# A change to a kernel

A Trainium2 kernel in Tile. Each change is traced through the code before it is run; then its result is given, and at the end why.

## The inputs

From the reference program:

~~~python
kernel_name = 'mk_gnn_ffn_d1_gnn_r8_0ffe34'
~~~

The reference program's inputs, by name, type and shape:

~~~text
x: float32 [6250, 256]
src: int32 [100000]
dst: int32 [100000]
L0_gnn_W: float32 [256, 256]
L0_gnn_att_src: float32 [8, 32]
L0_gnn_att_dst: float32 [8, 32]
L0_gnn_bias: float32 [256]
L0_gnn_ln_scale: float32 [256]
L0_gnn_ln_bias: float32 [256]
L0_ffn_W_gat: float32 [256, 16]
L0_ffn_att_src: float32 [4, 4]
L0_ffn_att_dst: float32 [4, 4]
L0_ffn_b_gat: float32 [16]
L0_ffn_ln_gamma: float32 [16]
L0_ffn_ln_beta: float32 [16]
L0_ffn_W1: float32 [4, 256, 512]
L0_ffn_b1: float32 [4, 512]
L0_ffn_W2: float32 [4, 512, 256]
L0_ffn_b2: float32 [4, 256]
L0_ffn_edge_index: int32 [2, 131072]
~~~

## The kernel

This version passes the check below. Parts that the changes do not touch are left out, as marked.

~~~python
import math
from contextlib import ExitStack
import concourse.bass as bass
import concourse.tile as tile
from concourse import mybir
from concourse._compat import with_exitstack
from concourse.masks import make_identity
F32 = mybir.dt.float32
F16 = mybir.dt.float16
BF = mybir.dt.bfloat16
I32 = mybir.dt.int32
I16 = mybir.dt.int16
AF = mybir.ActivationFunctionType
OP = mybir.AluOpType
AX = mybir.AxisListType
P = 128
N = 6250
NT = 49
D = 256
BIG = 1.0e30
OOB = 1048576.0
EPS = 1e-5
WS = 256.0
TB = 7
HOLD = 44
ZP = 3
KP = 35
KM = 2
KT = 1
BT = 3, 8, 12, 13, 13
NS = 20
YA = 4
XD = 0
XB = 7
YG = 5
SB = 3
NB = 4
NBB = 3
YBB = 5
LE = 3
SF = 16
LP = 6
LB = 0
PST = 1
GP = 7
ZLAG = 2
FAR = 64
S0 = 80
SG = 20
RG = 30
EG = 2, 0
EF = 1, 0
def raw(t, off, ap):
    return bass.AP(tensor=t.tensor, offset=t.offset + off, ap=ap)
def ioff(ap):
    return bass.IndirectOffsetOnAxis(ap=ap, axis=0)
class Phase:
    def __init__(self, name, nch, heads, ch, ends, cut=None, split=False):
# ... lines 59 to 67 left out
        self.split = split
        self.cut = nch if cut is None else cut
        self.groups, self.tiles = [], []
        for lo, hi in ((0, self.cut), (self.cut, nch)):
            c0 = lo
            while c0 < hi:
                n = self.g if hi - c0 > ends[0] * self.g else self.g // 2 if hi - c0 > ends[1] * self.g else self.g // 4
                n = min(n - c0 % n, hi - c0)
                self.groups.append((c0, n))
                c0 += n
            n = ((hi - lo - 1) % 127 + 32) // 32 * 32 - 1 if hi - lo > 127 else hi - lo
            while lo < hi:
                self.tiles.append((lo, min(n, hi - lo)))
                lo += n
                n = 127
        self.q7 = len(self.tiles)
        self.nm = sum(c0 < self.cut for c0, _ in self.tiles)
class K:
    def __init__(self, ctx, tc, a, out):
        self.ctx, self.tc, self.nc, self.a, self.out = ctx, tc, tc.nc, a, out
        self.const = ctx.enter_context(tc.tile_pool(name="const", bufs=1))
        self.dram = ctx.enter_context(tc.tile_pool(name="dram", bufs=1, space=bass.MemoryType.DRAM))
        self.misc = ctx.enter_context(tc.tile_pool(name="misc", bufs=3, space=bass.MemoryType.PSUM))
    def ps(self, name="m"):
        return self.misc.tile([P, 512], F32, tag="misc", name=name)
    def constants(self):
        nc, c = self.nc, self.const
        nc.scalar.preload_act_table_set("natural_log_exp_and_others")
        self.ident = c.tile([P, P], F32, name="ident")
        make_identity(nc, self.ident)
        self.iota = c.tile([P, P], F32, name="iota")
        nc.gpsimd.iota(self.iota, pattern=[[1, P]], base=0, channel_multiplier=0,
                       allow_small_or_imprecise_dtypes=True)
        self.iota_b = c.tile([P, P], BF, name="iota_b")
        nc.vector.tensor_copy(self.iota_b, self.iota)
        self.diff = diff = self.ec.tile([P, P], F32, name="diff")
        nc.gpsimd.iota(diff, pattern=[[1, P]], base=0, channel_multiplier=-1,
                       allow_small_or_imprecise_dtypes=True)
        self.sd = self.ec.tile([P, 2, P], BF, name="sd")
        self.su = self.ec.tile([P, 2, P], F32, name="su")
        for t, i, v in ((self.sd, 0, 1), (self.sd, 1, 1 - P), (self.su, 0, -1), (self.su, 1, P - 1)):
            nc.vector.tensor_scalar(t[:, i, :], diff, float(v), None, op0=OP.is_equal)
        self.node = c.tile([P, 2, NT], F32, name="node")
        nc.gpsimd.iota(self.node, pattern=[[FAR * P, 2], [P, NT]], base=0, channel_multiplier=1,
                       allow_small_or_imprecise_dtypes=True)
        self.iota16 = self.ec.tile([P, SB * P], I16, name="iota16")
        nc.gpsimd.iota(self.iota16, pattern=[[1, SB * P]], base=0, channel_multiplier=0)
        self.crow = self.ec.tile([8, P], F32, name="crows")
        nc.gpsimd.iota(self.crow, pattern=[[P, P]], base=-P, channel_multiplier=P * P,
                       allow_small_or_imprecise_dtypes=True)
        self.plus = c.tile([P, 1], F32, name="plus1")
        nc.vector.memset(self.plus, 1.0)
        self.none = c.tile([P, 1], F32, name="minus1")
        nc.vector.memset(self.none, -1.0)
    def expander(self, ph, tmp):
        nc = self.nc
        w = P * ph.h
        t = tmp.tile([P, P, ph.h], F32, tag="S0", name=f"expf{ph.n}")
        nc.gpsimd.iota(t, pattern=[[1, P], [0, ph.h]], base=0, channel_multiplier=-1,
                       allow_small_or_imprecise_dtypes=True)
        ph.exp = ph.pool.tile([P, w], BF, name=f"exp{ph.n}")
        nc.vector.tensor_scalar(ph.exp, t.rearrange("p a b -> p (a b)"), 0.0, None, op0=OP.is_equal)
    def structure(self, ph, dstf, srcf, tmp):
        nc, c, q = self.nc, self.const, ph.q
        n = ph.n
        if ph.split:
            ph.start = self.starts_matmul(ph, dstf, tmp)
        else:
            ph.start = self.starts_gather(ph, dstf, tmp)
        iota_q = self.iota[:, None, :].to_broadcast([P, q, P])
        iss = tmp.tile([P, q, P], F32, tag="S5", name=f"iss{n}")
        nc.vector.tensor_tensor(iss[:, :, 1:], dstf[:, :, 1:], dstf[:, :, : P - 1], op=OP.not_equal)
        nc.vector.memset(iss[:, :, 0:1], 1.0)
        ph.pen = ph.pool.tile([P, q, P + 1], BF, name=f"pen{n}")
# ... lines 142 to 144 left out
        seg = tmp.tile([P, q, P], F32, tag="S1", name=f"seg{n}")
        for i in range(q):
            nc.vector.tensor_tensor_scan(seg[:, i, :], iss[:, i, :], iss[:, i, :], 0.0, OP.max, OP.max)
        if ph.split:
            ph.segT = ph.pool.tile([P, q * P], BF, name=f"segT{n}")
        ph.srcT = ph.pool.tile([P, q * P], I32, name=f"srcT{n}")
        for src, dst in ((srcf, ph.srcT),) + (((seg, ph.segT),) if ph.split else ()):
            for i0 in range(0, q, 4):
                m = min(4, q - i0)
                pt = self.psr.tile([P, 512], F32, tag="srt", name="trn")
# ... lines 155 to 158 left out
        cols = tmp.tile([P, 3, q], F32, tag="cols", name=f"cols{n}")
# ... lines 160 to 162 left out
        ph.hidx = ph.pool.tile([P, q], I32, name=f"hidx{n}")
        nc.vector.tensor_scalar(ph.hidx, dstf[:, :, 0], float(N - 1), None, op0=OP.min)
        st, pn = ph.start(0)
        ph.ne = c.tile([P, NT], F32, name=f"ne{n}")
        nc.vector.tensor_tensor(ph.ne, pn[:, :NT], st[:, :NT], op=OP.is_gt)
        ph.aidx = c.tile([P, NT], I32, name=f"aidx{n}")
        nc.vector.tensor_tensor(ph.aidx, st[:, :NT], ph.ne, op=OP.mult)
        ph.used = c.tile([P, 1], I32, name=f"used{n}")
        nc.vector.tensor_copy(ph.used, st[:, NT - 1:NT])
        nc.vector.scalar_tensor_tensor(st[:, :NT], ph.ne, -OOB, st[:, :NT], op0=OP.mult, op1=OP.add)
        ph.zidx = ph.pool.tile([P, NT], I32, name=f"zidx{n}")
        nc.vector.tensor_scalar(ph.zidx, st[:, :NT], OOB, None, op0=OP.add)
        if ph.split:
            st, pn = ph.start(1)
            ph.mult = c.tile([P, NT], F32, name=f"mult{n}")
# ... lines 178 to 180 left out
    def squares(self, ph, tmp):
        nc, q, n = self.nc, ph.q, ph.n
        ph.SQ = self.dram.tile([5, q * P * P], BF, name=f"SQ{n}")
        def parts(x, hi, lo, m, tag):
            i = tmp.tile(m, I32, tag=tag[0], name="sqi")
            j = tmp.tile(m, I32, tag=tag[1], name="sqj")
            nc.vector.tensor_tensor(i, x, x, op=OP.mult)
            nc.vector.tensor_single_scalar(j, i, P - 1, op=OP.bitwise_and)
            nc.scalar.copy(lo, j)
            nc.vector.tensor_single_scalar(i, i, 16383 - (P - 1), op=OP.bitwise_and)
            nc.scalar.copy(hi, i)
        rq = [tmp.tile([P, q, P], BF, tag=t, name=f"rq{n}") for t in ("S0", "S2", "S5", "efsrc")]
# ... lines 193 to 197 left out
        row = tmp.tile([1, 5, P], BF, tag="cnt", name=f"sqr{n}")
# ... lines 199 to 201 left out
        rd = self.dram.tile([5, P], BF, name=f"sqd{n}")
        nc.sync.dma_start(rd.rearrange("(o s) e -> o s e", o=1), row)
        ph.sqr = ph.pool.tile([5, P], BF, name=f"sqc{n}")
        nc.sync.dma_start(ph.sqr, rd)
    def starts_matmul(self, ph, dstf, tmp):
        nc, q, n = self.nc, ph.q, ph.n
        hl = tmp.tile([P, q, 2, P], BF, tag="S2", name=f"hl{n}")
        di = tmp.tile([P, q, P], I32, tag="S3", name=f"di{n}")
        d2 = tmp.tile([P, q, P], I32, tag="S4", name=f"dj{n}")
# ... lines 211 to 215 left out
        rd = tmp.tile([P, q, 2, P + 1], BF, tag="S0", name=f"rd{n}")
        nc.vector.memset(rd[:, :, 0, 0:1], 1.0)
        nc.vector.memset(rd[:, :, 1, 0:1], 0.0)
        for i in range(q):
            pr = self.psr.tile([P, 512], F32, tag="srt", name="prev")
# ... lines 221 to 228 left out
    def starts_gather(self, ph, dstf, tmp):
        nc, q, n = self.nc, ph.q, ph.n
        rows = self.dram.tile([q * P, P], F32, name=f"dst{n}")
        nc.sync.dma_start(rows.rearrange("(q p) e -> p q e", p=P), dstf)
        hi = tmp.tile([P, 2, q], I32, tag="c7", name=f"hi{n}")
        hb = tmp.tile([P, 2, q], BF, name=f"hb{n}")
# ... lines 235 to 238 left out
        ol = tmp.tile([P, q, P], BF, tag="S2", name=f"ol{n}")
        oh = tmp.tile([P, q, NT], BF, tag="S4", name=f"oh{n}")
# ... lines 241 to 243 left out
        ph_ = self.pst.tile([P, 512], F32, tag="pst", name="hist")
        for i in range(q):
            nc.tensor.matmul(ph_[:, :NT], lhsT=ol[:, i, :], rhs=oh[:, i, :], start=(i == 0), stop=(i == q - 1))
        hs = tmp.tile([P, 2, NT], F32, tag="none", name=f"hs{n}")
        nc.vector.tensor_copy(hs[:, 0, :], ph_[:, :NT])
        up = tmp.tile([P, 2, P], F32, tag="S0", name=f"up{n}")
        nc.vector.memset(up[:, 0, :], 1.0)
        nc.vector.tensor_scalar(up[:, 1, :], self.diff, 0.0, None, op0=OP.is_gt)
        pc = self.pst.tile([P, 512], F32, tag="pst", name="smaller")
        for j in range(2):
            nc.tensor.matmul(pc[:, j * NT:(j + 1) * NT], lhsT=up[:, j, :], rhs=hs[:, 0, :], start=True, stop=True)
        ct = tmp.tile([P, 2, NT], F32, tag="less", name=f"ct{n}")
# ... lines 256 to 260 left out
        ci = tmp.tile([P, NT], I32, tag="zh", name=f"ci{n}")
        nc.vector.tensor_copy(ci, ct[:, 1, :])
        st = tmp.tile([P, NT + 1], F32, tag="st", name=f"st{n}")
        nc.vector.memset(st[:, NT:], 0.0)
        cnt = tmp.tile([P, NT], F32, tag="cnt", name=f"cnt{n}")
        for k in range(NT):
            r = tmp.tile([P, P], F32, tag="ind", name="crows", bufs=16)
# ... lines 268 to 273 left out
    def successors(self, st):
        nc = self.nc
        pn = self.psr.tile([P, 512], F32, tag="srt", name="next")
        nc.tensor.matmul(pn[:, :NT], lhsT=self.su[:, 0, :], rhs=st[:, :NT], start=True, stop=False)
        nc.tensor.matmul(pn[:, :NT], lhsT=self.su[:, 1, :], rhs=st[:, 1:], start=False, stop=True)
        return pn
    def starts(self, ph, half, rd, dstf, tmp):
        nc, q, n = self.nc, ph.q, f"{ph.n}{half}"
        st = tmp.tile([P, NT + 1], F32, tag="st", name=f"st{n}")
        nc.vector.memset(st[:, NT:], 0.0)
        cnt = tmp.tile([P, NT], F32, tag="cnt", name=f"cnt{n}")
        for k0 in range(0, NT, SB):
            m = min(SB, NT - k0)
            ind = [tmp.tile([P, SB * P], BF, tag="ind", name=f"ind{n}", bufs=16) for _ in range(q)]
# ... lines 288 to 290 left out
            pr = (self.psr.tile([P, 512], F32, tag="srt", name="rows") if k0 // SB % 2 else
                  self.pst.tile([P, 512], F32, tag="pst", name="rows"))
# ... lines 293 to 298 left out
            for j in range(m):
                less = tmp.tile([P, P], F32, tag="less", name="less")
# ... lines 301 to 307 left out
    def chains(self, ph, cols, tmp):
        nc, c, q, n = self.nc, self.const, ph.q, ph.n
        L = q * P
        W = L + 4
        hd = self.dram.tile([3, W], F32, name=f"hd{n}")
        for i in range(3):
            nc.sync.dma_start(raw(hd, i * W + 2, [[1, P], [P, q]]), cols[:, i, :])
        padding = tmp.tile([1, 3, 2], F32, tag="padding", name=f"padding{n}")
# ... lines 316 to 319 left out
        h3 = tmp.tile([q, 3, P], F32, tag="S2", name=f"h3{n}")
        l3 = tmp.tile([q, 3, P], F32, tag="S3", name=f"l3{n}")
        sl = tmp.tile([q, 2, P], F32, tag="S4", name=f"sl{n}")
# ... lines 323 to 334 left out
        crow = tmp.tile([q, P], F32, tag="S5", name=f"crow{n}")
# ... lines 336 to 340 left out
        sd = self.dram.tile([q, 2, P], F32, name=f"sd{n}")
        nc.sync.dma_start(sd, sl)
        srow = [tmp.tile([1, L], F32, tag=f"S{i}", name=f"srow{i}{n}") for i in range(2)]
# ... lines 344 to 347 left out
        LP = ph.tiles[-1][0] + P + 1
        WP = max(LP, L) + 1
        hvd = self.dram.tile([3, WP], F32, name=f"hvd{n}")
# ... lines 351 to 353 left out
        none = tmp.tile([1, 3, WP - L], F32, tag="none", name=f"none{n}")
# ... lines 355 to 359 left out
        c7 = tmp.tile([P, 3, ph.q7], F32, tag="c7", name=f"c7{n}")
        hrow = tmp.tile([P, ph.q7, P], F32, tag="S0", name=f"hrow{n}")
        runs = []
        for i, (c0, _) in enumerate(ph.tiles):
            if runs and c0 == ph.tiles[i - 1][0] + 127:
                runs[-1][1] += 1
            else:
                runs.append([i, 1])
        for lo, m in runs:
            o = ph.tiles[lo][0]
# ... lines 370 to 382 left out
        ph.gidx = ph.pool.tile([P, ph.q7], I32, name=f"gidx{n}")
        ph.sidx = ph.pool.tile([P, ph.q7], I32, name=f"sidx{n}")
        nc.vector.tensor_copy(ph.gidx, c7[:, 1, :])
        nc.vector.tensor_copy(ph.sidx, c7[:, 2, :])
        hvr = tmp.tile([P, ph.q7], F32, tag="hvr", name=f"hvr{n}")
        nc.vector.scalar_tensor_tensor(hvr, c7[:, 0, :], 0.0, c7[:, 0, :], op0=OP.is_ge, op1=OP.add)
        nc.vector.tensor_scalar(hvr, hvr, 1.0, None, op0=OP.subtract)
        ph.L = ph.pool.tile([P, ph.q7, P], F32, name=f"L{n}")
        nc.vector.tensor_tensor(ph.L, hrow, hvr[:, :, None].to_broadcast([P, ph.q7, P]), op=OP.is_equal)
        ph.pc = ph.pool.tile([ph.h, ph.q7, P + 1], BF, name=f"pc{n}")
# ... lines 393 to 398 left out
    def zinit(self, ph, tmp):
        nc = self.nc
        rows = ph.nch * P
        ph.Z = self.dram.tile([rows, ph.h], F32, name=f"Z{ph.n}")
        ph.Zh = self.dram.tile([ph.q * P, ph.h], F32, name=f"Zh{ph.n}")
        ph.P = self.dram.tile([rows, ph.w2], F32, name=f"P{ph.n}")
        tot = rows * ph.h // P
        big = tmp.tile([P, 512], F32, tag="S4", name="bigneg")
# ... lines 407 to 411 left out
    def pinit(self, ph, tmp, anchors):
        nc = self.nc
        zc = tmp.tile([P, 512], F32, name="zeros")
        nc.vector.memset(zc, 0.0)
        tot = (ph.nch - ph.cut) * ph.w2
        zp = ph.P[ph.cut * P:, :].rearrange("(p a) w -> p (a w)", p=P)
        for i, o in enumerate(range(0, tot, 512)):
            m = min(512, tot - o)
            with self.tc.issue_after(anchors[i % len(anchors)][1]):
                nc.scalar.dma_start(zp[:, o:o + m], zc[:, :m])
    def zfill(self, ph, adst, ks, before):
        nc = self.nc
        for k in ks:
            s = nc.gpsimd.indirect_dma_start(
                out=ph.Z[:, :], out_offset=ioff(ph.zidx[:, k:k + 1]), in_=adst[:, k, :],
                in_offset=None, bounds_check=ph.nch * P - 1, oob_is_err=False)
            for o in before:
                self.tc.declare_no_dep(s.ins, o.ins, reason="rows of other nodes")
            before.append(s)
    def zheads(self, ph, adtab, tmp):
        nc = self.nc
        zh = tmp.tile([P, ph.q, ph.h], F32, tag="zh", name=f"zh{ph.n}")
        for i in range(ph.q):
            nc.gpsimd.indirect_dma_start(
                out=zh[:, i, :], out_offset=None, in_=adtab[:, :], in_offset=ioff(ph.hidx[:, i:i + 1]),
                bounds_check=N - 1, oob_is_err=False)
        nc.sync.dma_start(ph.Zh.rearrange("(q p) h -> p q h", p=P), zh)
    def group(self, ph, gi, table, gp, wp):
        nc, H, C, F = self.nc, ph.h, ph.c, ph.f
        c0, n = ph.groups[gi]
        R = n * H
        qi, cc = c0 // P, c0 % P
        hg = ph.g // 2
        ga = [gp.tile([P, hg, ph.w2], F32, tag="ga", name="ga") for _ in range(0, n, hg)]
        parts = [(x, i * hg, min(n - i * hg, hg)) for i, x in enumerate(ga)]
        for i in range(n):
            pool = nc.gpsimd.indirect_dma_start(
                out=ga[i // hg][:, i % hg, :ph.w1], out_offset=None, in_=table[:, :],
                in_offset=ioff(ph.srcT[:, c0 + i:c0 + i + 1]), bounds_check=N - 1, oob_is_err=False)
        zl = wp.tile([P, ph.g, H], F32, tag="zl", name="zl")
        nc.sync.dma_start(zl[1:, :n, :], ph.Z.rearrange("(c e) h -> e c h", e=P)[1:, c0:c0 + n, :])
        nc.sync.dma_start(zl[0:1, :n, :], ph.Zh.rearrange("(o c) h -> o c h", o=1)[:, c0:c0 + n, :])
        asr = wp.tile([P, ph.g, H], F32, tag="asr", name="asr")
# ... lines 455 to 457 left out
        if not ph.split:
            sq = wp.tile([5, ph.g * P], BF, tag="sq", name="sq")
# ... lines 460 to 466 left out
        pe = wp.tile([P, P + 1], F32, tag="pe", name="pe")
        act = nc.scalar.copy(pe[:R], pen)
        t = wp.tile([P, 4, P], F32, tag="t", name="t")
# ... lines 470 to 477 left out
        wm = wp.tile([P, 2, P], F32, tag="wm", name="wm")
# ... lines 479 to 487 left out
    def group_sums(self, ph, state, wp, rp, sub, per_bank, banks=(), first=None):
        nc, H, C, F = self.nc, ph.h, ph.c, ph.f
        c0, n, ga, sq = state
        for s0 in range(0, n, sub):
# ... lines 492 to 497 left out
            if ph.split:
                gb = wp.tile([P, 3, sub, ph.w2], BF, tag="gb", name="gb", bufs=32 // sub)
# ... lines 500 to 504 left out
            M = wp.tile([P, sub, P], BF if ph.split else F32, tag="M", name="M", bufs=32 // sub if ph.split else 2)
# ... lines 506 to 509 left out
            else:
                pd = self.md.tile([P, sub, P], F32, tag="md", name="md")
# ... lines 512 to 515 left out
            ob = wp.tile([P, sub, ph.w2], F32, tag="ob", name="ob", bufs=32 // sub if ph.split else 2)
            for b0 in range(0, m, per_bank):
                mb = min(per_bank, m - b0)
                turn = b0 // per_bank % (2 + len(banks))
                if turn < 2:
                    po = rp.tile([P, 512], F32, tag="po", name="po")
                else:
                    po = banks[turn - 2][0].tile([P, 512], F32, tag=banks[turn - 2][1], name="po")
# ... lines 524 to 532 left out
    def carry_rows(self, ph, q, prev, cp, end=None):
# ... lines 534 to 536 left out
        r0 = cp.tile([P, ph.w2], F32, tag="r0", name="r0")
# ... lines 538 to 545 left out
    def carry(self, ph, q, r0, cp):
# ... lines 547 to 549 left out
        m0 = cp.tile([H, 3, P], F32, tag="m0", name="m0")
# ... lines 551 to 558 left out
        sc = cp.tile([P, 2, H], F32, tag="sc", name="sc")
# ... lines 560 to 563 left out
        g = cp.tile([P, ph.w2], F32, tag="g", name="g")
# ... lines 565 to 567 left out
    def carry_gather(self, ph, q, cp):
        nc = self.nc
        rows = sum(ph.tiles[q]) * P
        ag = cp.tile([P, ph.w2], F32, tag="ag", name="ag")
        nc.gpsimd.indirect_dma_start(
            out=ag, out_offset=None, in_=ph.P[:rows, :], in_offset=ioff(ph.gidx[:, q:q + 1]),
            bounds_check=rows - 1, oob_is_err=False)
        return ag
    def carry_add(self, ph, g, ag, cp):
        nc, H = self.nc, ph.h
        e = cp.tile([P, 3, H], F32, tag="e", name="e")
        nc.vector.tensor_tensor(e[:, 0, :], ag[:, ph.w1:], g[:, ph.w1:], op=OP.max)
        nc.vector.tensor_tensor(e[:, 1, :], ag[:, ph.w1:], e[:, 0, :], op=OP.subtract)
        nc.vector.tensor_tensor(e[:, 2, :], g[:, ph.w1:], e[:, 0, :], op=OP.subtract)
        nc.scalar.activation(e[:, 1:, :], e[:, 1:, :], AF.Exp)
        gs = cp.tile([P, ph.w2], F32, tag="gs", name="gs")
        self.scale_rows(ph, ag, e[:, 1, :])
        self.scale_rows(ph, g, e[:, 2, :], gs)
        nc.vector.tensor_tensor(ag[:, :ph.w1], ag[:, :ph.w1], gs[:, :ph.w1], op=OP.add)
        nc.vector.tensor_copy(ag[:, ph.w1:], e[:, 0, :])
    def carry_put(self, ph, q, ag):
        rows = sum(ph.tiles[q]) * P
        self.nc.gpsimd.indirect_dma_start(
            out=ph.P[:rows, :], out_offset=ioff(ph.sidx[:, q:q + 1]), in_=ag, in_offset=None,
            bounds_check=rows - 1, oob_is_err=False)
    def after(self, instructions):
        st = ExitStack()
        for i in instructions:
            st.enter_context(self.tc.issue_after(i))
        return st
# ... lines 598 to 607 left out
            def rest():
                with self.tc.If(ph.reach > ph.cut * P):
                    list(self.some(ph, table, gp, wp, rp, cp, sub, per_bank,
                                   range(ng, len(ph.groups)), range(nm, ph.q7), []))
# ... lines 612 to 647 left out
    def scale_rows(self, ph, x, s, out=None):
        nc, H, C, F = self.nc, ph.h, ph.c, ph.f
        out = x if out is None else out
        nc.vector.tensor_tensor(out[:, :F].rearrange("p (h c) -> p h c", h=H),
                                x[:, :F].rearrange("p (h c) -> p h c", h=H),
                                s[:, :, None].to_broadcast([P, H, C]), op=OP.mult)
        nc.vector.tensor_tensor(out[:, F:ph.w1], x[:, F:ph.w1], s, op=OP.mult)
    def rstd(self, out, var, tmp, tag, scale=1.0):
        nc = self.nc
        n = var.shape[-1]
        v = tmp.tile([P, 3, n], F32, tag=f"rs{tag}{n}", name="rs", bufs=2)
        x, y, t = (v[:, i, :n] for i in range(3))
        nc.vector.tensor_scalar(x, var, scale, EPS, op0=OP.mult, op1=OP.add)
        nc.scalar.activation(t, x, AF.Ln)
        nc.scalar.activation(y, t, AF.Exp, scale=-0.5)
        nc.vector.tensor_tensor(t, y, y, op=OP.mult)
        nc.vector.scalar_tensor_tensor(t, t, -0.5, x, op0=OP.mult, op1=OP.mult)
        nc.vector.scalar_tensor_tensor(out, t, 1.5, y, op0=OP.add, op1=OP.mult)
    def load_rows(self, eng, tile_, src, k0, m, cols):
        full = m if (k0 + m) * P <= N else m - 1
        if full:
            eng.dma_start(tile_[:, :full, :], src[k0 * P:(k0 + full) * P, :].rearrange("(k p) d -> p k d", p=P))
        if full < m:
            r = N - (k0 + full) * P
            eng.dma_start(tile_[:r, full, :], src[(k0 + full) * P:N, :])
    def store_rows(self, dst, tile_, k0, m, eng=None):
        eng = eng or self.nc.sync
        full = m if (k0 + m) * P <= N else m - 1
        if full:
            eng.dma_start(dst[k0 * P:(k0 + full) * P, :].rearrange("(k p) d -> p k d", p=P), tile_[:, :full, :])
        if full < m:
            r = N - (k0 + full) * P
            eng.dma_start(dst[(k0 + full) * P:N, :], tile_[:r, full, :])
    def phase0(self, ph, p0, rp):
        nc, a, c = self.nc, self.a, self.const
        H = 8
        wc = self.ec.tile([P, 2, D + 2 * H], F32, name="wc")
        nc.scalar.dma_start(wc[:, :, :D], a["L0_gnn_W"].rearrange("(k p) d -> p k d", p=P))
        att = p0.tile([P, 2, D], F32, name="att")
        for i, nm in enumerate(("L0_gnn_att_src", "L0_gnn_att_dst")):
            nc.scalar.dma_start(att[:, i, :], raw(a[nm], 0, [[0, P], [1, D]]))
        wa = p0.tile([P, 2, D], F32, name="wa")
# ... lines 690 to 693 left out
        self.T1 = self.dram.tile([N, D + H], F32, name="T1")
        self.AD1 = self.dram.tile([N, H], F32, name="AD1")
        self.ad1 = self.ec.tile([P, NT, H], F32, name="ad1")
        self.mv = self.ec.tile([P, NT, 2], F32, name="mv")
        self.rs = self.ec.tile([P, NT], F32, name="rs0")
        self.nmr = self.ec.tile([P, NT], F32, name="nmr")
        self.XN = self.dram.tile([NT * P, D], F32, name="XN")
# ... lines 701 to 703 left out
    def phase0_rows(self, b, p0, rp, wc):
        nc, a, H = self.nc, self.a, 8
        k0 = b * TB
        x = p0.tile([P, TB, D], F32, tag="x", name="x", bufs=2)
# ... lines 708 to 710 left out
        st = p0.tile([P, TB, 6], F32, tag="st6", name="st6", bufs=2)
# ... lines 712 to 718 left out
        for i0 in range(0, TB, 2):
            m = min(2, TB - i0)
            pt = self.ps("xT")
            xn = p0.tile([P, 2, D], F32, tag="xn", name="xn", bufs=3)
# ... lines 723 to 731 left out
            xT = p0.tile([P, 4, P], F32, tag="xnT", name="xnT", bufs=3)
            nc.scalar.copy(xT[:, :2 * m].rearrange("p a b -> p (a b)"), pt[:, :2 * m * P])
            for i in range(m):
                k = k0 + i0 + i
                po = rp.tile([P, 512], F32, tag="po", name="po")
# ... lines 737 to 739 left out
                t = p0.tile([P, D + 2 * H], F32, tag="t1", name="t1", bufs=4)
# ... lines 741 to 744 left out
    def bcast(self, name, m, pool=None):
        t = (pool or self.const).tile([P, m], F32, name=f"bc_{name}")
        self.nc.scalar.dma_start(t, raw(self.a[name], 0, [[0, P], [1, m]]))
        return t
    def residuals(self, p, anchors):
        nc, a = self.nc, self.a
        lb = self.bcast("L0_gnn_ln_bias", D, self.ec)
        g = p.tile([1, D], F32, tag="rx", name="gbias")
        gs = p.tile([1, 3, D], BF, tag="ro", name="gparts")
# ... lines 754 to 759 left out
        self.GB = self.dram.tile([3, D], BF, name="GB")
        nc.scalar.dma_start(self.GB.rearrange("(o s) d -> o s d", o=1), gs)
        self.XB = self.dram.tile([NT * P, D], F32, name="XB")
        for k in range(0, NT, 2):
            m = min(2, NT - k)
            with self.tc.issue_after(anchors[2 + k * RG // NT][0]):
                x = p.tile([P, 2, D], F32, tag="rx" if k % 4 else "ro", name="rx")
# ... lines 767 to 769 left out
                nc.vector.tensor_tensor(x[:, :m], x[:, :m], lb[:, None, :].to_broadcast([P, m, D]), op=OP.add)
                nc.sync.dma_start(self.XB[k * P:(k + m) * P, :].rearrange("(k p) d -> p k d", p=P), x[:, :m])
    def gnn_edges(self, ph, tmp):
        nc, a = self.nc, self.a
        out = []
        E = a["dst"].shape[0]
        full = E // P
        fq = full // P
        for nm, pad in (("dst", 8191), ("src", 0)):
            ti = tmp.tile([P, ph.q, P], I32, tag="S3" if nm == "dst" else "S1", name=f"ei{nm}")
# ... lines 780 to 787 left out
            tf = tmp.tile([P, ph.q, P], F32, tag=f"ef{nm}", name=f"ef{nm}")
            if nm == "src":
                nc.vector.tensor_scalar(tf, ti, float(N - 1), None, op0=OP.min)
            else:
                nc.vector.tensor_scalar(tf, ti, 8191.0, None, op0=OP.min)
            out.append(tf)
        return out
    def sort_edges(self, ph, tmp, sp, out, anchors):
        nc, a = self.nc, self.a
        ei = a["L0_ffn_edge_index"]
        T = 1024
        pi = sp.tile([P, 1], I32, name="pi")
        nc.gpsimd.iota(pi, pattern=[[0, 1]], base=0, channel_multiplier=1)
        bit = sp.tile([P, 8], I32, name="bit")
# ... lines 802 to 805 left out
        sgn = sp.tile([P, 9], F32, name="sgn")
        nc.vector.tensor_scalar(sgn[:, :8], bit, -2.0, 1.0, op0=OP.mult, op1=OP.add)
        chg = sp.tile([P, 8], F32, name="chg")
        nc.vector.tensor_copy(chg[:, 0:1], sgn[:, 0:1])
        nc.vector.tensor_tensor(chg[:, 1:8], sgn[:, 1:8], sgn[:, 0:7], op=OP.mult)
        def buf(nm):
            return sp.tile([P, T], F32, tag="key", name=nm, bufs=2)
        steps = [0]
        def step(x, j, flip=False):
            steps[0] += 1
            if steps[0] <= S0:
                with self.tc.issue_after(self.early):
                    return step_(x, j, flip)
            with self.tc.issue_after(anchors[1 + (steps[0] - S0) * SG // (153 - S0)][0]):
                return step_(x, j, flip)
        def step_(x, j, flip):
            y = buf("y")
            xv = x.rearrange("p (n w d) -> p n w d", w=2, d=j)
            yv = y.rearrange("p (n w d) -> p n w d", w=2, d=j)
            lo, hi, oh = xv[:, :, 0, :], xv[:, :, 1, :], yv[:, :, 1, :]
            if flip:
                hi, oh = hi[:, :, ::-1], oh[:, :, ::-1]
            nc.vector.tensor_tensor(yv[:, :, 0, :], lo, hi, op=OP.min)
            nc.vector.tensor_tensor(oh, lo, hi, op=OP.max)
            return y
        x = buf("x0")
        e2 = ei.rearrange("s (p t) -> s p t", p=P)
        for t in range(0, T, 512):
            k = x[:, t:t + 512].bitcast(I32)
            si = sp.tile([P, 512], I32, tag="rx", name="si")
            di = sp.tile([P, 512], I32, tag="ro", name="dii")
# ... lines 837 to 854 left out
        for s in range(1, 8):
            y = buf("ys")
            nc.vector.tensor_scalar(y, x, chg[:, s:s + 1], None, op0=OP.mult)
            x = self.flip_pt(y, buf, sp)
# ... lines 859 to 867 left out
        kd = self.dram.tile([P, T], F32, name="keys")
        nc.sync.dma_start(kd, x)
        kt = tmp.tile([P, ph.q, P], F32, tag="S0", name="kt")
        nc.sync.dma_start(kt, kd.rearrange("a t -> (a t)").rearrange("(q p e) -> p q e", p=P, e=P))
        ki = kt.bitcast(I32)
        kj = tmp.tile([P, ph.q, P], I32, tag="S1", name="kj")
        nc.vector.tensor_single_scalar(kj, ki, 13, op=OP.logical_shift_right)
        nc.vector.tensor_single_scalar(kj, kj, 16383, op=OP.bitwise_and)
        tf = tmp.tile([P, ph.q, P], F32, tag="efdst", name="sdst")
        nc.vector.tensor_copy(tf, kj)
        out.append(tf)
        kj2 = tmp.tile([P, ph.q, P], I32, tag="S2", name="kj2")
        nc.vector.tensor_single_scalar(kj2, ki, 8191, op=OP.bitwise_and)
        tf = tmp.tile([P, ph.q, P], F32, tag="efsrc", name="ssrc")
        nc.vector.tensor_copy(tf, kj2)
        out.append(tf)
    def flip_pt(self, x, buf, sp):
        nc = self.nc
        y = buf("yt")
        for h in range(2):
            pt = self.psr.tile([P, 512], F32, tag="srt", name="srt")
            for b in range(4):
                o = (h * 4 + b) * P
                nc.tensor.transpose(pt[:, b * P:(b + 1) * P], x[:, o:o + P], self.ident)
            nc.scalar.copy(y[:, h * 512:(h + 1) * 512], pt)
        return y
    def weights(self, wp, anchors):
        nc, a, c = self.nc, self.a, self.const
        self.wd = self.dram.tile([8, P, 2, 1024], F16, name="wd")
        self.b1 = c.tile([P, 4, 4], F32, name="b1")
        nc.scalar.dma_start(self.b1, a["L0_ffn_b1"].rearrange("e (f p) -> p e f", p=P))
        for e in range(4):
            for i, src, w in ((e, a["L0_ffn_W1"][e].rearrange("(k p) f -> p k f", p=P), 512),
                              (e + 4, a["L0_ffn_W2"][e].rearrange("(f p) d -> p f d", p=P), 256)):
                for h in range(2):
                    with self.tc.issue_after(anchors[8 + 3 * i + h][1]):
                        s = wp.tile([P, 512], F32, tag="wst", name="wst")
                        m = 512 // w
                        nc.scalar.dma_start(s.rearrange("p (k f) -> p k f", f=w), src[:, h * m:(h + 1) * m])
                        hl = wp.tile([P, 2, 512], F16, tag="whl", name="whl")
                        self.split(hl[:, 0], hl[:, 1], s)
                        nc.sync.dma_start(self.wd[i][:, :, h * 512:(h + 1) * 512], hl)
        H = 4
        wg = self.wg = c.tile([P, 2, 24], F32, name="wg")
        nc.scalar.dma_start(wg[:, :, :16], a["L0_ffn_W_gat"].rearrange("(k p) d -> p k d", p=P))
        t = wp.tile([P, 2, 16], F32, name="wgt")
        at = wp.tile([P, 2, 16], F32, name="wga")
# ... lines 915 to 920 left out
    def split(self, hi, lo, x):
        nc = self.nc
        nc.scalar.mul(hi, x, WS)
        nc.vector.scalar_tensor_tensor(lo, x, WS, hi, op0=OP.mult, op1=OP.subtract)
    def nodes1(self, ph, nx, np_, rp, pf, tp):
        nc, c = self.nc, self.const
        sc = self.bcast("L0_gnn_ln_scale", D, np_)
        self.Y = self.dram.tile([5, NT * P, D], F32, name="Y")
        self.xf = [self.slot([P, 2, 4, P], F32, "xf") for _ in range(-(-NT // 4))]
        self.w1, self.w2 = [], []
        for e in range(4):
            self.w1.append(self.slot([P, 2, 2, 512], F16, "w1", e == 3))
            self.w2.append(self.slot([P, 2, 4, 256], F16, "w2", e == 3))
        self.T2 = self.dram.tile([N, 20], F32, name="T2")
        self.AD2 = self.dram.tile([N, 4], F32, name="AD2")
        self.t2 = c.tile([P, NT, 24], F32, name="t2")
        one = np_.tile([3, P], BF, name="one")
        nc.vector.memset(one, 1.0)
        gb = np_.tile([3, D], BF, name="gb")
        nc.scalar.dma_start(gb, self.GB)
        before, done = [], []
        for b, k0 in enumerate(range(0, NT, NB)):
            nb = min(NB, NT - k0)
            A = np_.tile([P, NB, ph.w1], F32, tag="A", name="A", bufs=NBB)[:, :nb, :]
            for i in range(nb):
                self.gather_a(ph, A[:, i, :], k0 + i)
            done.append(range(k0, k0 + nb))
            rc = np_.tile([P, NB, 8], F32, tag="rc", name="rc", bufs=4)[:, :nb]
            nc.vector.tensor_scalar(rc, A[:, :, D:D + 8], 1e-16, None, op0=OP.add)
            nc.vector.reciprocal(rc, rc)
            nc.vector.tensor_tensor(rc, rc, ph.ne[:, k0:k0 + nb, None].to_broadcast([P, nb, 8]), op=OP.mult)
            ys = np_.tile([P, NB, D], F32, tag="ys", name="ys", bufs=YBB)[:, :nb, :]
            sm = np_.tile([P, NB], F32, tag="s0", name="sums", bufs=4)[:, :nb]
            for i in range(nb):
                k = k0 + i
                xb = np_.tile([P, D], F32, tag="xb", name="xb", bufs=3)
                nc.sync.dma_start(xb, self.XN[k * P:(k + 1) * P, :])
                z = A[:, i, :D]
                eng = nc.gpsimd if k >= NB * NBB and k % ZP == 1 else nc.vector
                eng.tensor_tensor(z.rearrange("p (h c) -> p h c", h=8), z.rearrange("p (h c) -> p h c", h=8),
                                        rc[:, i, :, None].to_broadcast([P, 8, 32]), op=OP.mult)
                pz = (rp.tile([P, 512], F32, tag="po", name="pz") if i % 2 else
                      pf.tile([P, 512], F32, tag=("pm", "py")[i // 2 % 2], name="pz"))
# ... lines 964 to 966 left out
                q = np_.tile([P, D], F32, tag="q", name="q", bufs=3)
                nc.scalar.activation(q, pz[:, :D], AF.Exp, bias=self.none)
                nc.vector.scalar_tensor_tensor(ys[:, i, :], q, 1.0, pz[:, :D], op0=OP.min, op1=OP.max,
                                               accum_out=sm[:, i:i + 1])
            nm, var, scale = self.moments(ys, sm, np_)
            if k0 == HOLD // NB * NB:
                for w in self.w1 + self.w2:
                    nc.vector.tensor_copy(w[:, 0, 0, 0:1], ys[:, 0, 0:1])
            rs = np_.tile([P, NB], F32, tag="nrs", name="nrs", bufs=4)[:, :nb]
            self.rstd(rs, var, np_, "1", scale)
            for i in range(nb):
                k = k0 + i
                y = ys[:, i, :]
                xb = np_.tile([P, D], F32, tag="xb2", name="xb2", bufs=4)
                nc.sync.dma_start(xb, self.XB[k * P:(k + 1) * P, :])
                nc.vector.scalar_tensor_tensor(y, y, nm[:, i:i + 1], sc, op0=OP.add, op1=OP.mult)
                nc.vector.scalar_tensor_tensor(y, y, rs[:, i:i + 1], xb, op0=OP.mult, op1=OP.add)
                nc.sync.dma_start(self.Y[4, k * P:(k + 1) * P, :], y)
            mean, var, _ = self.moments(ys, None, np_)
            rs2 = np_.tile([P, 2, NB], F32, tag="nrs2", name="nrs2", bufs=4)[:, :, :nb]
            self.rstd(rs2[:, 0], var, np_, "2")
            nc.vector.scalar_tensor_tensor(rs2[:, 1], mean, -1.0, rs2[:, 0], op0=OP.mult, op1=OP.mult)
            for i in range(nb):
                k = k0 + i
                xn = np_.tile([P, D], F32, tag="xn2", name="xn2", bufs=3)
                if k % 4 < XD:
                    nc.vector.tensor_scalar(xn, ys[:, i, :], rs2[:, 0, i:i + 1], rs2[:, 1, i:i + 1],
                                            op0=OP.mult, op1=OP.add)
                else:
                    nc.scalar.activation(xn, ys[:, i, :], AF.Identity, bias=rs2[:, 1, i:i + 1],
                                         scale=rs2[:, 0, i:i + 1])
                pt = self.ps("x2T")
# ... lines 999 to 1002 left out
                if i == 0:
                    pg = tp.tile([P, NB, 24], F32, tag="tp", name="t2p")
# ... lines 1005 to 1011 left out
    def moments(self, x, sums, np_):
        nc, m = self.nc, x.shape[1]
        if sums is not None:
            w = np_.tile([P, 2, NB], F32, tag="mw", name="mw", bufs=4)[:, :, :m]
            nc.vector.tensor_scalar(w[:, 0], sums, -1.0 / D, None, op0=OP.mult)
            for i in range(m):
                j = np_.tile([P, D], F32, tag="sq", name="sq", bufs=1)
                nc.scalar.activation(j, x[:, i, :], AF.Square, bias=w[:, 0, i:i + 1], accum_out=w[:, 1, i:i + 1])
            return w[:, 0], w[:, 1], 1.0 / D
        mv = np_.tile([P, NB, 2], F32, tag="mv", name="mv", bufs=8)[:, :m]
        st = np_.tile([P, NB, 6], F32, tag="st6", name="nst", bufs=8)[:, :m]
# ... lines 1023 to 1026 left out
    def slot(self, shape, dtype, name, last=False):
        return self.lx.tile(shape, dtype, tag="last" if last else "slot", name=name, bufs=2 if last else NS)
    def gather_a(self, ph, A, k):
        return self.nc.gpsimd.indirect_dma_start(
            out=A, out_offset=None, in_=ph.P[:, :], in_offset=ioff(ph.aidx[:, k:k + 1]),
            bounds_check=ph.nch * P - 1, oob_is_err=False)
    def experts(self, fp, pf):
        nc = self.nc
        for e in range(4):
            for w, i in ((self.w1[e], e), (self.w2[e], e + 4)):
                nc.scalar.dma_start(w.rearrange("p s k f -> p s (k f)"), self.wd[i])
        b2 = fp.tile([P, 4, D], F32, name="b2")
        nc.scalar.dma_start(b2, raw(self.a["L0_ffn_b2"], 0, [[0, P], [D, 4], [1, D]]))
        self.xs = []
        for e in range(4):
            for b in range(-(-NT // 4)):
                nt = min(4, NT - b * 4)
                if e == 0:
                    x = self.slot([P, 2, 2, 512], F16, "xs")
                    xv = x.rearrange("p s j (k t) -> p s j k t", t=P)
                    nc.scalar.copy(xv[:, 0, :, :nt], self.xf[b][:, :, :nt])
                    nc.vector.tensor_tensor(xv[:, 1, :, :nt], self.xf[b][:, :, :nt], xv[:, 0, :, :nt], op=OP.subtract)
                    self.xs.append(x)
                T = nt * P
                t0 = b * 512
                hh = fp.tile([P, 4, 512], F16, tag="hh", name="hh", bufs=2)
                hl = fp.tile([P, 4, 512], F16, tag="hl", name="hl", bufs=2)
                for f in range(4):
                    pm = pf.tile([P, 512], F32, tag="pm", name="pm")
                    n = 0
                    for ww, xx in ((0, 0), (1, 0), (0, 1)):
                        for j in range(2):
                            nc.tensor.matmul(pm[:, :T], lhsT=self.w1[e][:, ww, j, f * P:(f + 1) * P],
                                             rhs=self.xs[b][:, xx, j, :T], start=(n == 0), stop=(n == 5))
                            n += 1
                    ge = fp.tile([P, 512], F32, tag="ge", name="ge", bufs=3)
                    gelu = nc.scalar.activation(ge[:, :T], pm[:, :T], AF.Gelu, bias=self.b1[:, e, f:f + 1],
                                                scale=1.0 / WS)
                    nc.vector.tensor_copy(hh[:, f, :T], ge[:, :T])
                    nc.vector.tensor_tensor(hl[:, f, :T], ge[:, :T], hh[:, f, :T], op=OP.subtract)
                self.gelu = gelu.ins
                yb = fp.tile([P, 4, D], F32, tag="yb", name="yb", bufs=2)
                for t in range(0, nt, 2):
                    m = min(2, nt - t)
                    py = pf.tile([P, 512], F32, tag="py", name="py")
                    for u in range(m):
                        n = 0
                        for f in range(4):
                            for xx, ww in ((hh, 0), (hh, 1), (hl, 0)):
                                nc.tensor.matmul(py[:, u * D:(u + 1) * D], lhsT=xx[:, f, (t + u) * P:(t + u + 1) * P],
                                                 rhs=self.w2[e][:, ww, f, :], start=(n == 0), stop=(n == 11))
                                n += 1
                    nc.vector.scalar_tensor_tensor(
                        yb[:, t:t + m, :], py[:, :m * D].rearrange("p (a d) -> p a d", a=m), 1.0 / WS,
                        b2[:, e:e + 1, :].to_broadcast([P, m, D]), op0=OP.mult, op1=OP.add)
                nc.sync.dma_start(self.Y[e, t0:t0 + T, :].rearrange("(k p) d -> p k d", p=P), yb[:, :nt, :])
    def loops(self, ph, np_):
        nc = self.nc
        V = nc.vector
        far = np_.tile([P, 20], F32, name="far")
# ... lines 1087 to 1089 left out
        e = np_.tile([P, 2, NT, 4], F32, name="le")
        q = np_.tile([P, NT, 4], F32, name="lq")
# ... lines 1092 to 1101 left out
        w = np_.tile([P, NT // 2 + 1, 16], F32, name="lw")
# ... lines 1103 to 1109 left out
    def nodes2_begin(self, ffn, np_, anchors):
        nc, a = self.nc, self.a
        bg = self.bcast("L0_ffn_b_gat", 16)
        lg = self.bcast("L0_ffn_ln_gamma", 16)
        lb = self.bcast("L0_ffn_ln_beta", 16)
        ear = np_.tile([P, 4, 4], F32, name="ear")
        nc.gpsimd.iota(ear, pattern=[[1, 4], [-1, 4]], base=0, channel_multiplier=0,
                       allow_small_or_imprecise_dtypes=True)
        nc.vector.tensor_scalar(ear, ear, 0.5, None, op0=OP.is_gt)
        V = nc.vector
        lh = np_.tile([P, 4], F32, name="lh")
        V.tensor_reduce(lh, lb.rearrange("p (h e) -> p e h", h=4), axis=AX.X, op=OP.add)
        top = np_.tile([P, NT], F32, name="top")
        V.tensor_scalar(top, ffn.ne, 0.5, 2.0 * BIG, op0=OP.subtract, op1=OP.mult)
        self.g2 = bg, lg, lh, ear, top
        self.ys = [self.load_y(k) for k in range(NS + 2 + YA)]
    def load_y(self, k):
        i = k % (NS + 2 + YA)
        if i < YA:
            y = self.ya.tile([P, 4, D], F32, tag="y", name="ya", bufs=YA)
        else:
            y = self.slot([P, 4, D], F32, "y", i >= NS + YA)
        self.nc.sync.dma_start(y, self.Y[:4, k * P:(k + 1) * P, :].rearrange("e p d -> p e d"))
        return y
    def nodes2(self, ph, np_, anchors):
        nc = self.nc
        with self.after((self.gelu, anchors[-1][1])):
            nc.scalar.preload_act_table_set("natural_log_exp_and_others")
        As, batches = [], []
        for nb in BT:
            batches.append((sum(m for _, m in batches), nb))
        for k0, nb in batches:
            A = np_.tile([P, nb, ph.w2], F32, name=f"A2{k0}")
            for i in range(nb):
                nc.gpsimd.indirect_dma_start(
                    out=A[:, i, :], out_offset=None, in_=ph.P[:, :], in_offset=ioff(ph.aidx[:, k0 + i:k0 + i + 1]),
                    bounds_check=ph.nch * P - 1, oob_is_err=False)
            As.append(A)
        gates = []
        for i, (k0, nb) in enumerate(batches):
            gates.append(self.gates(k0, nb, As[i], ph, np_))
            if i:
                self.combine(*batches[i - 1], gates[i - 1], np_)
        self.combine(*batches[-1], gates[-1], np_)
    def gates(self, k0, nb, A, ph, np_):
        nc = self.nc
        V = nc.vector
        bg, lg, lb, ear, top = self.g2
        def tl(shape, nm, bufs=1):
            n = math.prod(shape)
            t = np_.tile([P, n // nb * max(BT)], F32, tag=nm, name=nm, bufs=bufs)[:, :n]
            names = "abc"[:len(shape)]
            return t.rearrange(f"p ({' '.join(names)}) -> p {' '.join(names)}", **dict(zip(names, shape)))
# ... lines 1163 to 1170 left out
        M = tl([nb, 4], "gM")
        V.tensor_tensor(M, m, s, op=OP.max)
# ... lines 1173 to 1222 left out
    def combine(self, k0, nb, gw, np_):
        nc = self.nc
        V = nc.vector
        for i in range(nb):
            k = k0 + i
            r = min(P, N - k * P)
            x1 = np_.tile([P, D], F32, tag="x1", name="x1", bufs=XB)
            nc.sync.dma_start(x1, self.Y[4, k * P:(k + 1) * P, :])
            y = self.ys[k]
            late = k >= KP
            three = not late and k % KM < KT
            n = 3 if three else 2
            dg = np_.tile([P, 3, P], F32, tag="dg", name="dg", bufs=3)
            pb = self.ps("gb2")[:, :D]
            if not late:
                nc.tensor.matmul(pb, lhsT=self.ident, rhs=x1, start=True, stop=False)
            for u in range(n):
                nc.scalar.mul(dg[:, u, :], self.ident, gw[:, i, 1 + u:2 + u])
                nc.tensor.matmul(pb, lhsT=dg[:, u, :], rhs=y[:, 1 + u, :], start=(u == 0 and late), stop=(u == n - 1))
            o = np_.tile([P, D], F32, tag="o", name="o", bufs=3)
            V.scalar_tensor_tensor(o, y[:, 0, :], gw[:, i, 0:1], pb, op0=OP.mult, op1=OP.add)
            if late:
                nc.scalar.mul(y[:, 3, :], y[:, 3, :], gw[:, i, 3:4])
                nc.gpsimd.tensor_tensor(x1, x1, y[:, 3, :], op=OP.add)
                V.tensor_tensor(o, o, x1, op=OP.add)
            elif not three:
                V.scalar_tensor_tensor(o, y[:, 3, :], gw[:, i, 3:4], o, op0=OP.mult, op1=OP.add)
            nc.sync.dma_start(self.out[k * P:k * P + r, :], o[:r])
            if k + NS + 2 + YA < NT:
                self.ys.append(self.load_y(k + NS + 2 + YA))
@with_exitstack
def kernel_body(ctx, tc, args, out):
    nc = tc.nc
    k = K(ctx, tc, args, out)
    gnn = Phase("g", -(-args["dst"].shape[0] // P), 8, 32, EG)
    ffn = Phase("f", args["L0_ffn_edge_index"].shape[1] // P, 4, 4, EF, cut=603, split=True)
    early = ExitStack()
    k.ec = early.enter_context(tc.tile_pool(name="ec", bufs=1))
    gnn.pool, ffn.pool = k.ec, k.const
    k.constants()
    tmp = early.enter_context(tc.tile_pool(name="tmp", bufs=1))
    k.pst = early.enter_context(tc.tile_pool(name="pst", bufs=PST, space=bass.MemoryType.PSUM))
    k.md = early.enter_context(tc.tile_pool(name="md", bufs=1, space=bass.MemoryType.PSUM))
    k.psr = early.enter_context(tc.tile_pool(name="psr", bufs=1, space=bass.MemoryType.PSUM))
    k.rp = rp = early.enter_context(tc.tile_pool(name="rp", bufs=2, space=bass.MemoryType.PSUM))
    dstf, srcf = k.gnn_edges(gnn, tmp)
    cols = k.structure(gnn, dstf, srcf, tmp)
    with tc.tile_pool(name="p0", bufs=1) as p0:
# ... lines 1271 to 1279 left out
    gp = early.enter_context(tc.tile_pool(name="gp", bufs=GP))
    wp = early.enter_context(tc.tile_pool(name="wp", bufs=2))
    cp = early.enter_context(tc.tile_pool(name="cp", bufs=1))
    sp = early.enter_context(tc.tile_pool(name="sp", bufs=1))
# ... lines 1284 to 1293 left out
    tmp2 = ctx.enter_context(tc.tile_pool(name="tmp2", bufs=1))
    gp2 = ctx.enter_context(tc.tile_pool(name="gp2", bufs=6))
    wp2 = ctx.enter_context(tc.tile_pool(name="wp2", bufs=2))
    rp2 = ctx.enter_context(tc.tile_pool(name="rp2", bufs=2, space=bass.MemoryType.PSUM))
    pf = ctx.enter_context(tc.tile_pool(name="pf", bufs=1, space=bass.MemoryType.PSUM))
    cp2 = ctx.enter_context(tc.tile_pool(name="cp2", bufs=2))
    k.lx = ctx.enter_context(tc.tile_pool(name="lx", bufs=1))
    if True:
        with tc.tile_pool(name="n1", bufs=1) as n1, \
                tc.tile_pool(name="tp", bufs=1, space=bass.MemoryType.PSUM) as tp:
# ... lines 1304 to 1308 left out
        k.lag = 1
        anchors = k.edges(ffn, k.T2, gp2, wp2, rp2, cp2, SF, SF)
        k.pinit(ffn, tmp2, anchors)
        with k.after(anchors[LP]):
            k.loops(ffn, tmp2)
        k.ya = ctx.enter_context(tc.tile_pool(name="ya", bufs=1))
        with tc.tile_pool(name="fp", bufs=1) as fp:
            k.experts(fp, pf)
    n2 = ctx.enter_context(tc.tile_pool(name="n2", bufs=1))
    k.nodes2_begin(ffn, n2, anchors)
    k.rest()
    k.nodes2(ffn, n2, anchors)
_INS = ['x', 'src', 'dst', 'L0_gnn_W', 'L0_gnn_att_src', 'L0_gnn_att_dst', 'L0_gnn_bias', 'L0_gnn_ln_scale',
        'L0_gnn_ln_bias', 'L0_ffn_W_gat', 'L0_ffn_att_src', 'L0_ffn_att_dst', 'L0_ffn_b_gat', 'L0_ffn_ln_gamma',
        'L0_ffn_ln_beta', 'L0_ffn_W1', 'L0_ffn_b1', 'L0_ffn_W2', 'L0_ffn_b2', 'L0_ffn_edge_index']
_OUTS = [((6250, 256), 'float32')]
def kernel(**inputs):
# ... lines 1326 to 1332 left out
    for name in _INS:
        a = _np.ascontiguousarray(inputs[name])
        arrays[f"in_{name}_dram"] = a
        args[name] = nc.dram_tensor(f"in_{name}_dram", a.shape, _mybir.dt.from_np(a.dtype), kind="ExternalInput").ap()
    outs = []
    for i, (shape, dtype) in enumerate(_OUTS):
        dt = _mybir.dt.from_np(_np.dtype(dtype))
        outs.append(nc.dram_tensor(f"out_{i}_dram", shape, dt, kind="ExternalOutput").ap())
# ... lines 1341 to 1345 left out
~~~

## The check

Each version is built for the chip and then run in the instruction-level simulator with its race detector on. The run must end, and the outputs must be finite and agree with the reference within bounds. A version can fail by a data race, a semaphore race, a deadlock, NaN or inf, wrong values, a read of memory that it has not written, or a refusal by the build. The simulator fills memory that was never written with NaN and refuses most reads of bytes that still belong to an earlier tile. Tile gives a tile its slot at its first write; tiles of one tag take their slots in the order in which the code first writes them, while other ready work may be reordered; a deadlock over slots is found when the kernel is built.

## Change 1, to the kernel above

~~~diff
--- before.py
+++ after.py
@@ -27,11 +27,11 @@
 KP = 35
 KM = 2
 KT = 1
-BT = 3, 8, 12, 13, 13
+BT = 3,8,12,13,13
 NS = 20
 YA = 4
+YX = 4
 XD = 0
-XB = 7
 YG = 5
 SB = 3
 NB = 4
@@ -1122,13 +1122,14 @@
         top = np_.tile([P, NT], F32, name="top")
         V.tensor_scalar(top, ffn.ne, 0.5, 2.0 * BIG, op0=OP.subtract, op1=OP.mult)
         self.g2 = bg, lg, lh, ear, top
-        self.ys = [self.load_y(k) for k in range(NS + 2 + YA)]
+        self.ys = [self.load_y(k) for k in range(self.ny)]
     def load_y(self, k):
-        i = k % (NS + 2 + YA)
-        if i < YA:
-            y = self.ya.tile([P, 4, D], F32, tag="y", name="ya", bufs=YA)
-        else:
-            y = self.slot([P, 4, D], F32, "y", i >= NS + YA)
+        i = k % self.ny
+        for n, pool, tag in self.yslots:
+            if i < n:
+                break
+            i -= n
+        y = pool.tile([P, 4, D], F32, tag=tag, name="y", bufs=n)
         self.nc.sync.dma_start(y, self.Y[:4, k * P:(k + 1) * P, :].rearrange("e p d -> p e d"))
         return y
     def nodes2(self, ph, np_, anchors):
@@ -1226,7 +1227,7 @@
         for i in range(nb):
             k = k0 + i
             r = min(P, N - k * P)
-            x1 = np_.tile([P, D], F32, tag="x1", name="x1", bufs=XB)
+            x1 = self.xp.tile([P, D], F32, tag="ga", name="x1")
             nc.sync.dma_start(x1, self.Y[4, k * P:(k + 1) * P, :])
             y = self.ys[k]
             late = k >= KP
@@ -1248,8 +1249,8 @@
             elif not three:
                 V.scalar_tensor_tensor(o, y[:, 3, :], gw[:, i, 3:4], o, op0=OP.mult, op1=OP.add)
             nc.sync.dma_start(self.out[k * P:k * P + r, :], o[:r])
-            if k + NS + 2 + YA < NT:
-                self.ys.append(self.load_y(k + NS + 2 + YA))
+            if k + self.ny < NT:
+                self.ys.append(self.load_y(k + self.ny))
 @with_exitstack
 def kernel_body(ctx, tc, args, out):
     nc = tc.nc
@@ -1315,6 +1316,10 @@
         with tc.tile_pool(name="fp", bufs=1) as fp:
             k.experts(fp, pf)
     n2 = ctx.enter_context(tc.tile_pool(name="n2", bufs=1))
+    yx = ctx.enter_context(tc.tile_pool(name="yx", bufs=1))
+    k.yslots = (YA, k.ya, "y"), (NS, k.lx, "slot"), (2, k.lx, "last"), (2, wp2, "M"), (YX, yx, "y")
+    k.ny = sum(n for n, _, _ in k.yslots)
+    k.xp = gp2
     k.nodes2_begin(ffn, n2, anchors)
     k.rest()
     k.nodes2(ffn, n2, anchors)
~~~

### Trace

1. Hunks in order.
 - Constants: `BT` is respaced with the same values, `YX = 4` is new, `XB` is removed.
 - `nodes2_begin` loads `self.ny` tiles instead of 26.
 - `load_y` chooses its pool and tag from `self.yslots`.
 - `combine`: `x1` moves from tag `x1` of `np_` to tag `ga` of `self.xp`.
 - `combine`: the refill distance becomes `self.ny`.
 - `kernel_body`: opens `yx`, builds `k.yslots` with `(2, wp2, "M")` in it, and sets `k.ny` and `k.xp = gp2` before `k.nodes2_begin`.

2. Names. `XB` was printed only at its definition and at the `x1` line, and both are gone. `k.yslots`, `k.ny` and `k.xp` are assigned before `k.nodes2_begin(ffn, n2, anchors)`, the first printed reader. `YX`, `YA` and `NS` are module constants. `k.ya`, `k.lx`, `wp2` and `gp2` are all entered on `ctx`, so they are still open here. No name is missing.

3. Index arithmetic of `load_y`. `ny` = 4 + 20 + 2 + 2 + 4 = 32.
 - k = 0: i = 0 < 4, so pool `ya`.
 - k = 4: i becomes 0 after subtracting 4, so `lx` tag `slot`.
 - k = 23: i = 19 < 20, still `slot`.
 - k = 24 and 25: `last`.
 - k = 26: i = 26 - 4 - 20 - 2 = 0 < 2, so `wp2` tag `M`. k = 27 likewise.
 - k = 28 to 31: `yx`.
 - k = 32 wraps to `ya`, and k = 48 lands on i = 48 - 32 = 16, in `slot`.
 In `combine`, `if k + self.ny < NT` appends tile 32 at k = 0 and tile 48 at k = 16, so `self.ys[k]` has an entry for every k below 49 before it is read. The wrap reuses a slot of the same tag, whose previous tile has its readers earlier in the same iteration. The rotation is consistent in itself.

4. Sizes in the shared tags. A y tile is [128, 4, 256] F32, 4096 bytes per partition. For the split phase `M` is `[P, sub, P]` BF with `bufs=32 // sub`. The call `k.edges(ffn, k.T2, gp2, wp2, rp2, cp2, SF, SF)` gives sub = 16, so M is 16 * 128 * 2 = 4096 bytes with 2 buffers. The entry `(2, wp2, "M")` agrees in size and count. `ga` is `[P, hg, ph.w2]` F32 with the pool's 6 buffers; `x1` needs 1024 bytes. The widths of `ga` come from lines left out of `__init__`, but a tag is sized to its largest tile, so `x1` fits either way.

5. Question: can `x1` in `ga` disturb the edge phase? The `x1` tiles are first written in `combine`, inside `k.nodes2`, which the code writes after `k.rest()`. Every `ga` tile of the edge groups comes earlier in that tag's order, and its readers do not need `x1`. Each `x1` is loaded whole from `self.Y[4, ...]` before the matmul or the GpSimd add reads it, and those operands stay in SBUF. This closes: the dependence runs one way, from groups to `x1`.

6. Question: does the same hold for the y tiles in `M`? The order in `kernel_body` is:
 `k.nodes2_begin(ffn, n2, anchors)`
 `k.rest()`
 `k.nodes2(ffn, n2, anchors)`
 `nodes2_begin` ends with `self.ys = [self.load_y(k) for k in range(self.ny)]`. The DMAs for k = 26 and 27 are therefore the next first writes of tag `M` after the groups already issued by `k.edges`. They take both `M` slots once those earlier groups release them.

7. Who releases those slots? The printed readers of `self.ys[26]` and `self.ys[27]` are in `combine`: the matmul with `rhs=y[:, 1 + u, :]`, the `scalar_tensor_tensor` on `y[:, 0, :]`, and, since 26 and 27 are below `KP = 35`, the path on `y[:, 3, :]`. With `BT` = 3, 8, 12, 13, 13 the batch starts are 0, 3, 11, 23 and 36. Nodes 26 and 27 are in the fourth batch, k0 = 23. Neither tile can be released before that batch's `combine`.

8. What does `rest` need? Its printed body is `with self.tc.If(ph.reach > ph.cut * P):` around `list(self.some(ph, table, gp, wp, rp, cp, sub, per_bank, range(ng, len(ph.groups)), range(nm, ph.q7), []))`. The `wp` it carries is that of the ffn call, `wp2`. The body of `some` is left out, but it receives the group range, `wp`, `rp`, `sub` and `per_bank`, which are the parameters of `group` and `group_sums`. `group_sums` writes `M = wp.tile([P, sub, P], ... tag="M", ...)` for every sub-block.

9. Is that range non-empty? `sort_edges` works on 128 x 1024 keys, and the ffn phase has `cut=603` with one chunk per 128 edges, so nch = 1024. The loop `for lo, hi in ((0, self.cut), (self.cut, nch))` makes groups on both sides of 603, so `rest` has the groups covering chunks 603 to 1023. The runtime value of `reach` does not matter for slots: the If's instructions are scheduled and given slots at build in any case.

10. Following the cycle.
 - First trip of `rest`: the first M tile asks for a slot of `M`. Both are held by y26 and y27, which were written earlier in code order.
 - They are freed only after `combine` of the batch at 23.
 - That `combine` reads `gw`, the output of `gates` on `A2` of that batch.
 - `A2` is gathered by `in_=ph.P[:, :]` with bounds `ph.nch * P - 1`, the whole of `ph.P`, and `rest` writes that DRAM tile through its carry scatters and, through lines left out, its group rows. The gather therefore has a read-after-write dependence on the If block.
 - The If block is one scheduling unit, so `combine` cannot be interleaved inside it either.
 So M in `rest` waits for y26 and y27, they wait for `combine`, it waits for the `ph.P` gathers, and those wait for `rest`.

11. Could reordering break the cycle? The y loads read only `self.Y[:4]`, written by `experts`, so their data does not wait for `rest`. Tiles of one tag are first written in code order, so M of `rest` cannot overtake y26 and y27. If the loads were delayed instead, M would still queue behind them. There is no third slot, since both users state `bufs` = 2. The cycle is present on every schedule.

12. Other new slots. `yx`, `ya`, `slot` and `last` have no tile in `rest`; `fp` is closed by then, and `xs`, `w1` and `w2` finish with `experts`. Those loads wait only on earlier work. For space, `yx` adds 4 * 4096 = 16384 bytes and the removed `x1` frees 7 * 1024 = 7168, a net growth of 9216 bytes per partition. The full total rests on lines left out and cannot be formed.

13. Weighing. The rotation, sizes and `x1` move hold. Lending both `M` slots to y tiles loaded ahead of `rest` closes a wait cycle that no schedule avoids, and the build finds such a cycle. A space refusal is possible but unproved. The forecast is a deadlock.

Verdict before the run: it deadlocks (chance of passing: 5 in 100).

### Result

The version deadlocked.

~~~text
DeadlockException: Deadlock detected!
Tile M_26036 (needed by I-25863, BassTileConditionalBlock from kernel.py::609) is waiting for a slot of tag 'M' (without tag= or offset=, a tile's tag is its name) of pool 'wp2' (bufs=2); all of that tag's slots are held by y_25851, y_25853.
Tile y_29592 (needed by I-29593, InstDMACopy from kernel.py::1133) is waiting for a slot of tag 'y' (without tag= or offset=, a tile's tag is its name) of pool 'ya' (bufs=4); all of that tag's slots are held by y_25799, y_25801, y_25803, y_25805.
Tile y_29711 (needed by I-29712, InstDMACopy from kernel.py::1133) is waiting for a slot of tag 'slot' of pool 'lx' (bufs=20); all of that tag's slots are held by y_25807, y_25809, y_25811, y_25813, y_25815, y_25817, y_25819, y_25821, y_25823, y_25825, y_25827, y_25829, y_25831, y_25833, y_25835, y_25837, y_25839, y_25841, y_25843, y_25845.
If the tiles on a line above must be live at the same time, raise bufs= for their tag or give some of them another tag.
  line 1346, in kernel: with _tile.TileContext(nc, schedule_with_timeline_sim=True) as tc:
~~~

## Trying a fix

Steps 6 to 11 found this fault. Holders `y_25851` and `y_25853` are nodes 26 and 27, and `M_26036` belongs to the conditional block of line 609. A repair must load the `M` pair after `rest`; the `ya` and `slot` waits are refills for nodes 32 and 36, stuck behind it.

~~~diff
--- before.py
+++ after.py
@@ -1123,5 +1123,5 @@
         V.tensor_scalar(top, ffn.ne, 0.5, 2.0 * BIG, op0=OP.subtract, op1=OP.mult)
         self.g2 = bg, lg, lh, ear, top
-        self.ys = [self.load_y(k) for k in range(self.ny)]
+        self.ys = [self.load_y(k) for k in range(self.ny - self.yslots[-1][0])]
     def load_y(self, k):
         i = k % self.ny
@@ -1137,4 +1137,5 @@
         with self.after((self.gelu, anchors[-1][1])):
             nc.scalar.preload_act_table_set("natural_log_exp_and_others")
+        self.ys += [self.load_y(k) for k in range(len(self.ys), self.ny)]
         As, batches = [], []
         for nb in BT:
@@ -1318,5 +1319,5 @@
     n2 = ctx.enter_context(tc.tile_pool(name="n2", bufs=1))
     yx = ctx.enter_context(tc.tile_pool(name="yx", bufs=1))
-    k.yslots = (YA, k.ya, "y"), (NS, k.lx, "slot"), (2, k.lx, "last"), (2, wp2, "M"), (YX, yx, "y")
+    k.yslots = (YA, k.ya, "y"), (NS, k.lx, "slot"), (2, k.lx, "last"), (YX, yx, "y"), (2, wp2, "M")
     k.ny = sum(n for n, _, _ in k.yslots)
     k.xp = gp2
~~~

Nodes 0 to 29 load before `rest` into tags it does not use. Nodes 30 and 31 take the `M` slots after its last M tile, and the list holds 32 entries before node 0 appends node 32. No wait leads from `rest` to `combine`. What remains is space: `yx` still adds 16384 bytes against 7168 freed, so some doubt stays. Chance of passing: 85 in 100.

The patched version passed the check.

The run confirms the order of first writes as the cure: with the last two loads in `nodes2`, the build finds no wait cycle and the outputs pass. The doubt about space is settled too. The patched version was not run on a chip. The patch cures the fault. The try's "must" is too strict: loading the `M` pair after `rest` is one repair, and leaving `(2, wp2, "M")` out of `k.yslots` would also remove this wait. It gives up the early load of two of the 32 y tiles and keeps the borrowed tags, the `yx` pool and the move of `x1`.

## Why change 1 failed

The deciding rule is in the check's statement: tiles of one tag are first written in code order, so when all of the tag's slots are held, a tile written later waits until an earlier holder's last reader is done. Before the change, `x1` and the y tiles used `np_`, `k.ya` and the tags `slot` and `last`, none of which `rest` needs. Early loads could therefore hold their slots across it.

On a chip. The build stops while the instructions are being ordered, so no program exists and nothing reaches a chip.

The trace in hindsight. The forecast was right, by the right cause; steps 6 to 11 decided it. Step 7 is wrong in one detail: being below `KP` does not by itself give a separate path on `y[:, 3, :]`. For 26, which is even, `three` holds and the matmul at u = 2 reads `y[:, 3, :]`; of the two, 27 takes the `elif not three` line. Its conclusion stands, because each of these readers is in `combine`.

For step 9, the message settles that the block needs an `M` tile. Steps 8 and 10 rest in part on the unseen body of `some`, though `carry_put` prints a write to `ph.P`. Step 13's doubt about space is settled by the patched version: it keeps the net growth of 9216 bytes per partition and builds.

To carry over. When a change lends slots of an existing tag to tiles loaded early, check whether code written later, here the conditional block of `rest`, still needs that tag, and whether the borrowers' last readers depend on that code.
